# A change to a kernel

A Trainium2 kernel in raw Bass. Each change is traced through the code before it is run; then its result is given, and at the end why.

## The inputs

From the reference program:

~~~python
kernel_name = 'mk_vit_tower_cls_d2_tok_img768_r4_c0331a'
~~~

The reference program's inputs, by name, type and shape:

~~~text
x: float32 [4, 3, 64, 64]
cls_tok: float32 [1, 1, 192]
L0_tok_W0: float32 [64, 48]
L0_tok_b0: float32 [64]
L0_tok_W1: float32 [64, 192]
L0_tok_b1: float32 [64]
L0_tok_W2: float32 [64, 768]
L0_tok_b2: float32 [64]
L0_tok_Wf: float32 [192, 192]
L0_tok_bf: float32 [192]
L0_tok_idx0: int32 [4096]
L0_tok_idx1: int32 [1024]
L0_tok_idx2: int32 [256]
L0_attn_sc_token: float32 [1, 196, 192]
L0_attn_W_qkv: float32 [192, 576]
L0_attn_W_proj: float32 [192, 192]
L0_attn_b_proj: float32 [192]
L0_ffn_phi: float32 [192, 32, 32]
L0_ffn_scale: float32 [1]
L0_ffn_w1: float32 [32, 192, 768]
L0_ffn_b1: float32 [32, 768]
L0_ffn_w2: float32 [32, 768, 192]
L0_ffn_b2: float32 [32, 192]
L1_attn_w_in: float32 [576, 192]
L1_attn_b_in: float32 [576]
L1_attn_w_sf: float32 [576, 3]
L1_attn_b_sf: float32 [576]
L1_attn_h: float32 [48, 512]
L1_attn_norm_w: float32 [192]
L1_attn_w_out: float32 [192, 192]
L1_attn_b_out: float32 [192]
L1_ffn_router_w: float32 [192, 8]
L1_ffn_wi: float32 [8, 192, 768]
L1_ffn_wo: float32 [8, 768, 192]
~~~

## The kernel

This version passes the check below. Parts that the changes do not touch are left out, as marked.

~~~python
from contextlib import ExitStack
import concourse.bass as bass
from concourse import mybir
STAGES = 5
P = 128
B = 4
D = 192
DC = 2
DK = D // DC
NP_ = 256
JT = NP_ // P
TAIL = B * JT
NT = TAIL + 1
L = NP_ + 1
QUAD = 32
# ... lines 16 to 22 left out
ds = bass.ds
# ... lines 24 to 26 left out
class Core:
    def __init__(self, nc, ctx):
        self.nc, self.ctx = nc, ctx
        self.in_stage, self.stage_sems = False, []
        self.ps = ctx.enter_context(nc.psum_tensor("banks", [P, 8, 512], F32))
# ... lines 32 to 38 stand in the diff
        self.half = self.sb("half", [P, NT])
        self.rs = self.sb("rs", [P, NT])
        self.vmin = self.sb("variance_floor", [P, NT])
        self.vd = self.sb("sum_of_squares", [P, NT])
        self.ones = self.sb("ones", [P, P])
# ... lines 44 to 46 left out
        self.preload, self.preload_late = [], []
        self.s_ident = self.sem("ident_loaded")
    def sb(self, name, shape, dt=F32, ctx=None):
        return (ctx or self.ctx).enter_context(self.nc.sbuf_tensor(name, shape, dt))
    def sem(self, name):
        s = self.nc.alloc_semaphore(name=name)
        if self.in_stage:
            self.stage_sems.append(s)
        return s
# ... lines 56 to 58 left out
class Norm:
# ... lines 60 to 66 left out
        self.turned = k.sem(f"{tag}_norm_turned")
# ... lines 68 to 86 left out
    def tensor(self, pe, bank, moments_known=False):
# ... lines 88 to 96 left out
        for n, t in enumerate(self.order):
            pe.wait_ge(self.normed, n + 1)
            for c in range(DC):
                at = (t % 2) * 2 * P + c * P
                mm = pe.transpose(k.ps[0:DK, t // 2, at:at + P], k.xn[:, t, c * DK:(c + 1) * DK],
                                  k.ident[:, :])
            mm.then_inc(self.turned, 1)
def turn_rows(k, pe, turned):
    for t in range(NT):
        for c in range(DC):
            at = (t % 2) * 2 * P + c * P
            mm = pe.transpose(k.ps[0:DK, t // 2, at:at + P], k.xn[:, t, c * DK:(c + 1) * DK], k.ident[:, :])
        mm.then_inc(turned, 1)
def copy_turned(k, act, turned, xt_ready):
    for g in range((NT + 1) // 2):
# ... lines 112 to 118 stand in the diff
E_TOK = 64
G_TOK = 16
FEAT = (3, 12, 48)
ROWS = (4096, 1024, 256)
def stage_tok(k, a):
    nc, ps = k.nc, k.ps
    PAIRS_ = B // 2
    with ExitStack() as st:
        def sb(name, shape, dt=F32):
            return k.sb(name, shape, dt, st)
# ... lines 129 to 137 left out
        w1 = sb("w1", [96, 2, E_TOK])
        w2 = sb("w2", [48, G_TOK, E_TOK])
# ... lines 140 to 149 left out
        phi = Phi(k, a, sb)
# ... lines 151 to 172 left out
        with nc.Block() as block:
            @block.sync
            def _(sp):
# ... lines 176 to 178 left out
                sp.dma_start(k.ident[:, :], a["ident"]).then_inc(k.s_ident, 16)
                phi.load(sp)
                sp.dma_start(w2[:, :, :], a["tw2"]).then_inc(w_in, 16)
                sp.dma_start(w1[:, :, :], a["tw1"]).then_inc(w_in, 16)
# ... lines 183 to 190 left out
                for b in range(B):
                    sp.dma_start(k.h[QUAD * b:QUAD * b + 1, TAIL, :], a["cls"]).then_inc(cls_in, 16)
                for dst, src, loaded in k.preload:
                    sp.dma_start(dst, src).then_inc(loaded, 16)
                sp.wait_ge(cls_in, 16 * B)
                sp.wait_ge(got0b, 16 * G_TOK)
                for dst, src, loaded in k.preload_late:
                    sp.dma_start(dst, src).then_inc(loaded, 16)
            @block.gpsimd
            def _(pool):
                pool.memset(k.h[:, TAIL, :], 0.0).then_inc(cls_zero, 1)
                pool.memset(k.half[:, :], -0.5).then_inc(k.s_half, 1)
                pool.memset(k.ones[:, :], 1.0).then_inc(k.s_ones, 1)
                pool.memset(k.dense[:, :], 1.0).then_inc(k.s_dense, 1)
                pool.wait_ge(idx_in, 48)
                for j in range(2):
                    pool.indirect_dma_start(g2[:, j, :], None, a["x2"],
                                            bass.IndirectOffsetOnAxis(ap=idx2[:, j:j + 1], axis=0)
                                            ).then_inc(got2, 16)
                for j in range(8):
                    pool.indirect_dma_start(g1[:, j, :], None, a["x1"],
                                            bass.IndirectOffsetOnAxis(ap=idx1[:, j:j + 1], axis=0)
# ... lines 213 to 308 left out
            def _(act):
# ... lines 310 to 359 left out
                act.activation(y0t[:, 1, 0:2 * P], ps[0:E_TOK, embed_bank(1, 0), 0:2 * P], ACT.Identity,
                               bias=tb[:, 0:1]).then_inc(yr0a, 1)
# ... lines 362 to 390 left out
DH = D // HEADS
# ... lines 392 to 395 left out
VW = QUAD
K_TILES = ((0, P), (P, P), (2 * P, 99), (2 * P + 98, 99))
# ... lines 398 to 400 left out
def alloc_attn(k, a, st):
# ... lines 402 to 407 left out
    k.one_row = k.sb("one_row", [P, 1], F32, st)
    k.sct = k.sb("sct", [DK, DC, SC], F32, st)
# ... lines 410 to 416 stand in the diff
        (k.head_mask[:, :, :], "head_mask"), (k.sum_of_row[:, :], "sum_of_row"),
        (k.one_row[:, :], "one_row"), (k.sct[:, :, :], "sct"), (k.vt[:, :, :], "vt0"))]
# ... lines 419 to 427 left out
        mm = pe.matmul(k.ps[0:99, 5, 256:256 + D], k.sct[:, d, 97:SC], k.wv[:, d, :],
                       start=d == 0, stop=d == DC - 1)
    mm.then_inc(v3_m, 1)
def copy_shared_keys(k, act, ksc_m, v3_m, ksc_r, v3_r):
    act.wait_ge(ksc_m, HC)
    act.wait_ge(v3_m, 1)
    for c in range(HC):
        src = k.ps[:, 1 + c // 2 * 4, c % 2 * 256:c % 2 * 256 + SC]
        act.activation(k.kt[:, c, :, L:NK], bc(src, 1, B), ACT.Identity, bias=k.one_row[:, 0:1]).then_inc(ksc_r, 1)
    act.activation(k.vt[0:99, 3 * B, :].rearrange("p (h v) -> p h v", v=VW)[:, :, 0:DH],
                   k.ps[0:99, 5, 256:256 + D].rearrange("p (h v) -> p h v", v=DH), ACT.Copy).then_inc(v3_r, 1)
def stage_attn(k, a):
    nc, ps = k.nc, k.ps
    with ExitStack() as st:
        def sb(name, shape, dt=F32):
            return k.sb(name, shape, dt, st)
# ... lines 444 to 475 left out
        csum, rcls_r, otc_r, proj_c = (k.sem(f"attn_cls_{n}") for n in ("sums", "rinv", "ot", "proj"))
        next_stats, next_moments, next_floor, next_squares, next_rstd, next_normed = (
            k.sem(f"attn_next_{n}") for n in ("stats", "moments", "floor", "squares", "rstd", "normed"))
        with nc.Block() as block:
            @block.gpsimd
            def _(pool):
# ... lines 482 to 490 left out
                for n in range(CHUNKS):
                    b, c = n // HC, n % HC
                    for i in range(4):
# ... lines 494 to 499 left out
                        at = QUAD * b + 4 * c + g
# ... lines 501 to 514 left out
            def _(pe):
# ... lines 516 to 557 left out
                def scores(n, i):
# ... lines 559 to 561 left out
                    for q in range(2):
                        g = i % 2 * 2 + q
                        row = slice(QUAD * g, QUAD * (g + 1))
# ... lines 565 to 684 left out
            def _(act):
# ... lines 686 to 711 left out
                for n in range(CHUNKS):
                    for i in range(4):
# ... lines 714 to 717 left out
                        at = 2 + s % 2 * 2
# ... lines 719 to 727 left out
            def _(dve):
# ... lines 729 to 743 left out
                def negmax(n, i):
# ... lines 745 to 748 left out
                    at = QUAD * 2 * p + DH
# ... lines 750 to 826 left out
def layout_attn(i):
# ... lines 828 to 841 left out
    row = np.arange(P)
    sums = (row[:, None] == row[None, :] // QUAD * QUAD + DH).astype(np.float32)
    return {
# ... lines 845 to 849 left out
        "one_row": (row % QUAD == DH).astype(np.float32).reshape(P, 1),
    }
EX = 32
SL = 32
ES = EX * SL
HID = 768
HJ = HID // P
# ... lines 857 to 879 stand in the diff
        self.rs = sb("phi_rnorm_scaled", [P, EC])
        self.diag = sb("phi_diag", [P, EC, P])
        self.wide = k.phi_factor
        self.sq_r, self.ss_m, self.ss_r, self.ssm_r, self.rn_r, self.rs_r, self.diag_r, self.wide_m, self.wide_r = (
            k.sem(f"phi_{n}") for n in ("squares", "ss", "ss_copied", "ss_max", "rnorm", "rnorm_scaled",
# ... lines 885 to 904 stand in the diff
        act.activation(self.ss[:, :], self.k.ps[:, bank, 0:EC], ACT.Copy).then_inc(self.ss_r, 1)
    def rnorms(self, pool):
# ... lines 907 to 911 left out
        pool.tensor_tensor(self.rn[:, :], self.ssm[:, :], k.half[:, 0:EC], ALU.pow).then_inc(self.rn_r, 1)
    def diagonals(self, act):
# ... lines 914 to 918 left out
        for e in range(EC):
            act.activation(self.diag[:, e, :], k.ident[:, :], ACT.Copy, scale=self.rs[:, e:e + 1]
                           ).then_inc(self.diag_r, 1)
    def spread(self, pe, bank):
# ... lines 923 to 943 stand in the diff
def soft_dispatch(k, a, slots, cwt):
    nc, ps = k.nc, k.ps
    ORDER = [0, TAIL, *range(1, TAIL)]
# ... lines 947 to 959 stand in the diff
        ngm = sb("ngm", [P, NT])
        f0 = sb("f0", [P, NT, EX])
        se = sb("se", [P, NT, EX])
        fs = sb("fs", [P, NT, EX])
        z = sb("z", [P, NT])
        zi = sb("zi", [P, NT])
        g = sb("g", [P, NT, EX])
        stats_r, moments, vmin_r, vd_r, rstd, normed, turned, xt_r = (
            k.sem(f"soft_norm_{n}") for n in ("stats", "moments", "floor", "squares", "rstd", "normed",
                                              "turned", "xt_ready"))
        logit, me_r, ngm_r, sub, exped, f0_r = (
            k.sem(f"soft_{n}") for n in ("logits", "expert_max", "max", "shifted", "exp", "max_factor"))
        se_r, fs_r, zi_r, f_r, dw_r, cw_r, g_r = (
            k.sem(f"soft_{n}") for n in ("sums", "weighted_sums", "zinv", "f", "dw", "cw", "g"))
        cw_t, cwt_r, sl_m, sl_r, dwc_out, dwb_in = (
# ... lines 975 to 991 stand in the diff
                pool.tensor_tensor(k.rs[:, TAIL - 2:NT], k.vd[:, TAIL - 2:NT], k.half[:, TAIL - 2:NT], ALU.pow
                                   ).then_inc(rstd, 1)
                for n, t in enumerate(ORDER):
# ... lines 995 to 997 left out
                    pool.tensor_tensor(cw[:, n % 2, :].rearrange("p (e s) -> p e s", e=EX),
                                       ex[:, n % EXR, :].rearrange("p (e s) -> p e s", e=EX),
                                       bc(f0[:, t, :], 2, SL), ALU.mult).then_inc(cw_r, 1)
            @block.tensor
            def _(pe):
                def turn_x(n):
                    t, bank = ORDER[n], 4 + n % 4
                    if t in LATE:
# ... lines 1006 to 1024 stand in the diff
                    if n == 0:
# ... lines 1026 to 1028 left out
                    for e in range(EC):
                        mm = pe.transpose(ps[:, 4 + e // 4, (e % 4) * P:(e % 4 + 1) * P],
# ... lines 1031 to 1048 stand in the diff
                for n in range(1, NT):
                    turn_x(n)
# ... lines 1051 to 1064 left out
            def _(act):
                def copy_xt(n):
# ... lines 1067 to 1073 stand in the diff
                    act.wait_ge(sub, n + 1)
                    act.activation(ex[:, n % EXR, :], ex[:, n % EXR, :], ACT.Exp).then_inc(exped, 1)
                    act.wait_ge(ngm_r, n + 1)
                    act.activation(f0[:, t, :], me[:, t, :], ACT.Exp, bias=ngm[:, t:t + 1]).then_inc(f0_r, 1)
# ... lines 1078 to 1099 left out
            def _(dve):
# ... lines 1101 to 1116 left out
                def shift(n):
# ... lines 1118 to 1124 left out
                    dve.tensor_tensor(ex[:, n % EXR, :].rearrange("p (e s) -> p e s", e=EX), x,
                                      bc(me[:, t, :], 2, SL), ALU.subtract).then_inc(sub, 1)
                    dve.tensor_reduce(ngm[:, t:t + 1], me[:, t, :], AXX, ALU.max,
                                      negate=True).then_inc(ngm_r, 1)
                def weights(n):
# ... lines 1130 to 1132 left out
                    dve.tensor_reduce(se[:, t, :], e3, AXX, ALU.add).then_inc(se_r, 1)
                    dve.wait_ge(se_r, n + 1)
                    dve.wait_ge(f0_r, n + 1)
                    dve.scalar_tensor_tensor(fs[:, t, :], f0[:, t, :], 1.0, se[:, t, :], ALU.mult,
                                             ALU.mult, accum_out=z[:, t:t + 1]).then_inc(fs_r, 1)
                    dve.reciprocal(g[:, t, :], se[:, t, :]).then_inc(g_r, 1)
                    dve.wait_ge(fs_r, n + 1)
# ... lines 1140 to 1163 stand in the diff
                        shift(n + 1)
                    if n < NT:
                        weights(n)
                    for m in quarters(n):
# ... lines 1168 to 1226 stand in the diff
                        mm = pe.matmul(ps[QUAD * b:QUAD * b + 1, TAIL - 1, 0:D], cwt[:, e, at:at + 1], eo[:, b, e, :],
                                       start=e == 0, stop=e == EC - 1)
                mm.then_inc(comb_c, 1)
                for t in range(TAIL):
                    if t == TAIL - 1:
                        pe.wait_ge(added, B)
                    out = ps[:, t, 0:D]
                    col = slice(t * P, (t + 1) * P)
                    for e in range(EC):
                        mm = pe.matmul(out, cwt[:, e, col], eo[:, t // JT, e, :], start=e == 0, stop=e == EC - 1)
                    mm.then_inc(comb, 1)
# ... lines 1238 to 1267 stand in the diff
                    dve.tensor_tensor(hh, hh, ps[QUAD * b:QUAD * b + 1, TAIL - 1, 0:D],
                                      ALU.add).then_inc(added, 1)
                def moments(n, t):
                    dve.wait_ge(added, B + n)
# ... lines 1272 to 1277 left out
                def normalize(n, t):
                    dve.wait_ge(next_rstd, n + 1)
                    dve.tensor_scalar(k.xn[:, t, :], k.h[:, t, :], k.mv[:, t, 0:1], k.rs[:, t:t + 1],
                                      ALU.subtract, ALU.mult).then_inc(next_normed, 1)
                moments(0, TAIL)
                for t in range(TAIL):
                    normalize(t, TAIL if t == 0 else t - 1)
                    dve.wait_ge(comb, t + 1)
                    dve.tensor_tensor(k.h[:, t, :], k.h[:, t, :], ps[:, t, 0:D], ALU.add).then_inc(added, 1)
                    moments(t + 1, t)
                normalize(TAIL, TAIL - 1)
            @block.gpsimd
            def _(pool):
                for n, t in enumerate((TAIL, *range(TAIL))):
                    pool.wait_ge(next_veps, n + 1)
# ... lines 1293 to 1303 stand in the diff
NH = 48
CH = 4
# ... lines 1306 to 1312 left out
GP_ = HG // 2
HROWS = 2 * NG
RMS_EPS = 1e-6
class Mixer:
    def __init__(self, k, st):
        def sb(name, shape):
            return k.sb(f"hy_{name}", shape, F32, st)
# ... lines 1320 to 1324 left out
        self.hrow = sb("row", [P, L])
# ... lines 1326 to 1332 left out
    def load_x0(self, sp, g):
        for u in range(GP_):
            row = 2 * CH * (g * GP_ + u)
# ... lines 1336 to 1343 left out
def hyena_inputs(k, a, x):
    nc, ps = k.nc, k.ps
    with ExitStack() as st:
        def sb(name, shape, dt=F32):
            return k.sb(name, shape, dt, st)
# ... lines 1349 to 1361 left out
        with nc.Block() as block:
# ... lines 1363 to 1381 left out
            def _(pe):
# ... lines 1383 to 1386 left out
                def product(q):
                    if q >= 2:
                        pe.wait_ge(ur, 3 * (q - 1))
                    if q == 5:
                        pe.wait_ge(cls_r, 1)
# ... lines 1392 to 1399 stand in the diff
                        mm.then_inc(um, 1)
                def turn(q):
# ... lines 1402 to 1431 left out
            def _(act):
                copy_turned(k, act, x_turned, xt_ready)
                act.wait_ge(pad, 1)
                def bias(q):
                    if q >= 2:
                        act.wait_ge(c2, q - 1)
                    for c in range(3):
                        act.wait_ge(um, 3 * q + c + 1)
                        src = ps[0:DK, 3 * (q % 2) + c, 0:512 if c < 2 else B]
                        dst = u[:, q % 2, 2 * c:2 * c + 2, 3:3 + NP_] if c < 2 else u[:, q % 2, :, 2]
# ... lines 1442 to 1444 left out
                def turned(q):
                    dst = x.x1 if q < 4 else x.v
# ... lines 1447 to 1482 left out
def hyena_mix(k, a, x):
    nc, ps = k.nc, k.ps
# ... lines 1485 to 1488 left out
    with ExitStack() as st:
        def sb(name, shape, dt=F32):
            return k.sb(name, shape, dt, st)
# ... lines 1492 to 1512 left out
        with nc.Block() as block:
# ... lines 1514 to 1558 left out
            def _(pe):
                def cls_source(m):
# ... lines 1561 to 1563 left out
                    row = slice(QUAD * g, QUAD * g + HROWS)
# ... lines 1565 to 1704 left out
    row = np.arange(P)
# ... lines 1706 to 1720 left out
SE = 8
# ... lines 1722 to 1726 left out
DB = D - P
# ... lines 1728 to 1737 left out
class Route:
    def __init__(self, k, st):
        def sb(name, shape, dt=F32):
            return k.sb(f"route_{name}", shape, dt, st)
        self.k = k
        self.rw = sb("router_w", [DK, DC, SE])
        self.tri = sb("before", [P, P])
# ... lines 1745 to 1777 left out
        def sem(name):
            return k.sem(f"route_{name}")
        self.c_in, self.zero, self.half_r, self.cleared = (
            sem(n) for n in ("consts_loaded", "zeros_ready", "tie_floor", "scratch_clear"))
        self.stats_r, self.moments_r, self.veps_r, self.rstd, self.normed, self.turned, self.xt_r = (
            sem(n) for n in ("stats", "moments", "veps", "rstd", "normed", "turned", "xt_ready"))
        self.lg, self.rank, self.total, self.step, self.shifted, self.pexp_r = (
            sem(n) for n in ("logits", "ranks", "totals", "step", "shifted", "exp"))
# ... lines 1786 to 1793 left out
    def load(self, sp, a):
        k = self.k
        for dst, n in ((self.rw[:, :, :], "rw"), (self.tri[:, :], "before"), (self.desc[:, :, :], "desc"),
                       (self.steps[:, :, :], "steps"), (self.lower[:, :, :], "lower"),
                       (self.tile_no[:, :, :], "tile_no"), (self.place[:, :, :], "place0")):
            sp.dma_start(dst, a[n]).then_inc(self.c_in, 16)
        sp.wait_ge(self.zero, 1)
        for t in range(ST + 1):
            sp.dma_start(k.sorted_x[t * P:(t + 1) * P, :], self.zeros[:, :]).then_inc(self.cleared, 16)
        sp.dma_start(k.sorted_y[ST * P:(ST + 1) * P, :], self.zeros[:, :]).then_inc(self.cleared, 16)
    def clear(self, pool):
        pool.memset(self.zeros[:, :], 0.0).then_inc(self.zero, 1)
        pool.memset(self.eqd[:, :, :], 0.5).then_inc(self.half_r, 1)
# ... lines 1807 to 1845 left out
        k, ps = self.k, self.k.ps
# ... lines 1847 to 1885 left out
    def gpsimd(self, pool):
# ... lines 1887 to 1893 left out
        for n in range(NT):
            pool.indirect_dma_start(k.sorted_x, bass.IndirectOffsetOnAxis(ap=self.desti[:, n:n + 1], axis=0),
                                    k.xn[:, n, :], None).then_inc(self.scattered, 16)
    def tensor(self, pe):
        k, ps = self.k, self.k.ps
        def turn_x(n):
            bank = (2, 2, 3, 3, 4, 4, 5, 5, 1)[n]
# ... lines 1901 to 1904 left out
            for c in range(DC):
                at = (n % 2) * 2 * P + c * P
                mm = pe.transpose(ps[0:DK, bank, at:at + P], k.xn[:, n, c * DK:(c + 1) * DK], k.ident[:, :])
            mm.then_inc(self.turned, 1)
        def logits(n):
# ... lines 1910 to 1916 stand in the diff
        keep_busy(k, pe, 0, 6)
        pe.wait_ge(self.c_in, 112)
# ... lines 1919 to 1939 left out
        pe.matmul(ps[:, 5, 0:SE], k.ones[:, :], self.cnt[:, :], start=True, stop=True).then_inc(self.total, 1)
# ... lines 1941 to 1947 left out
    def scalar(self, act):
        k, ps = self.k, self.k.ps
        act.wait_ge(self.nmr_r, 1)
        for n in range(4):
            act.activation(k.xn[:, n, :], k.h[:, ORDER_R[n], :], ACT.Identity, bias=self.nmr[:, n:n + 1],
                           scale=self.rs[:, n:n + 1]).then_inc(self.normed_a, 1)
        for g in range((NT + 1) // 2):
# ... lines 1955 to 1961 stand in the diff
        act.activation(self.pexp[:, :, :], self.sh[:, :, :], ACT.Exp).then_inc(self.pexp_r, 1)
        act.wait_ge(self.top_r, 1)
        for n in range(NT):
            act.activation(self.diag[:, n, :], k.ident[:, :], ACT.Copy, scale=self.top[:, n:n + 1]
                           ).then_inc(self.diag_r, 1)
def stage_switch(k, a, out):
    nc, ps, route = k.nc, k.ps, k.route
    with ExitStack() as st:
        def sb(name, shape, dt=F32):
            return k.sb(name, shape, dt, st)
# ... lines 1972 to 1980 left out
        xt_m, xt_r, h_m, h_a, h_v, y_m, y_r = (
            k.sem(f"switch_{n}") for n in ("x_turned", "xt_ready", "layer1", "relu_even", "relu_odd", "layer2",
# ... lines 1983 to 1986 left out
        with nc.Block() as block:
# ... lines 1988 to 2016 left out
            def _(pe):
# ... lines 2018 to 2021 left out
                def layer1(i, r, first=False):
                    pe.wait_ge(wi_in[r], i * 16 + 16)
                    pe.wait_ge(xt_r, i * RING + r + 1)
                    if not first:
                        pe.wait_ge(h_a, i * RING + r)
                        pe.wait_ge(h_v, i * RING + r)
                    for j in range(HJ):
                        pe.matmul(ps[:, 1 + j % 2, (j // 2) * P:(j // 2 + 1) * P], wi[r][:, j * P:(j + 1) * P],
                                  xst[:, r, 0, :], start=j < 2, stop=False)
                    for j in range(HJ):
                        half = slice(j % 2 * DB, (j % 2 + 1) * DB)
                        mm = pe.matmul(ps[:, 1 + j % 2, (j // 2) * P:(j // 2 + 1) * P],
                                       wi[r][half, HID + (j // 2) * P:HID + (j // 2 + 1) * P], xst[half, r, 1, :],
                                       start=False, stop=j >= HJ - 2)
                        if j >= HJ - 2:
                            mm.then_inc(h_m, 1)
                def layer2(i, r):
                    e = pe.value_load(tei[0:1, ds(i * RING + r, 1)], min_val=0, max_val=SE - 1)
                    pe.wait_ge(h_a, i * RING + r + 1)
                    pe.wait_ge(h_v, i * RING + r + 1)
                    for j in range(HJ):
                        mm = pe.matmul(ps[:, 5 + r, 0:D], hst[:, r, j % 2, j // 2, :],
                                       k.wo[:, ds(e, 1), j, :].rearrange("p e n -> p (e n)"),
                                       start=j == 0, stop=j == HJ - 1)
                    mm.then_inc(y_m, 1)
# ... lines 2047 to 2074 left out
                for n in range(NT):
                    keep_busy(k, pe, 7, 2)
                    pe.wait_ge(gathered[n], 16)
                    at = n % 2 * D
                    last = n % 2 == 1 or n == NT - 1
# ... lines 2080 to 2083 left out
            def _(act):
                def copy_xt(i, r):
                    act.wait_ge(xt_m, i * RING + r + 1)
                    act.activation(xst[:, r, 0, :], ps[:, 0, 0:P], ACT.Copy)
                    for q in range(2):
                        ins = act.activation(xst[q * DB:(q + 1) * DB, r, 1, :], ps[0:DB, 0, P:2 * P], ACT.Copy)
# ... lines 2090 to 2135 left out
    one = np.ones
# ... lines 2137 to 2225 left out
~~~

## The check

Each version is built for the chip and then run in the instruction-level simulator with its race detector on. The run must end, and the outputs must be finite and agree with the reference within bounds. A version can fail by a data race, a semaphore race, a deadlock, NaN or inf, wrong values, a read of memory that it has not written, or a refusal by the build. The simulator fills memory that was never written with NaN and refuses most reads of bytes that still belong to an earlier tile.

## Change 1, to the kernel above

~~~diff
--- before.py
+++ after.py
@@ -32,7 +32,7 @@
         self.ident = self.sb("ident", [P, P])
         self.h = self.sb("h", [P, NT, D])
         self.xn = self.sb("xn", [P, NT, D])
-        self.xt = self.sb("xt", [DK, DC, NT * P])
+        self.xt = self.sb("xt", [P, 2, NT * P])
         self.stats = self.sb("stats", [P, NT, 6])
         self.mv = self.sb("mv", [P, NT, 2])
         self.veps = self.sb("veps", [P, NT])
@@ -112,7 +112,7 @@
         n = min(2, NT - 2 * g)
         act.wait_ge(turned, 2 * g + n)
         act.activation(
-            k.xt[:, :, 2 * g * P:(2 * g + n) * P].rearrange("p c (t q) -> p t c q", t=n),
+            k.xt[0:DK, :, 2 * g * P:(2 * g + n) * P].rearrange("p c (t q) -> p t c q", t=n),
             k.ps[0:DK, g, 0:2 * n * P].rearrange("p (t c q) -> p t c q", t=n, c=DC),
             ACT.Copy).then_inc(xt_ready, 1)
 NORM_BANKS = (NT + 1) // 2
@@ -410,7 +410,7 @@
     k.x2 = k.sb("x2", [DK, DC, B, 98], F32, st)
     k.kt = k.sb("kt", [P, HC, B, NK], F32, st)
     k.vt = k.sb("vt", [P, 3 * B + 1, HEADS * VW], F32, st)
-    k.phi_factor = k.sb("phi_factor", [DK, ES], F32, st)
+    k.phi_factor = k.sb("phi_factor", [P, ES], F32, st)
     k.s_attn_w = k.sem("attn_weights_loaded")
     k.preload += [(dst, a[n], k.s_attn_w) for dst, n in (
         (k.wq[:, :, :], "wq"), (k.wk[:, :, :], "wk"), (k.wv[:, :, :], "wv"), (k.wp[:, :, :], "wp"),
@@ -857,23 +857,34 @@
 R = P // SL
 EC = EX // R
 L2_TINY = 1e-24
+SA, SB = P, D - P
+HES = ES // 2
+PAIR_N = EX // 2
+W1N = 3 * HID
+W2N = 2 * HJ * D
+EARLY1 = 3
+EARLY2 = 2
+PRING = 4
 def alloc_soft(k, a, st):
-    k.phi = k.sb("phi", [DK, DC, ES], F32, st)
-    k.w1 = [k.sb(f"soft_w1_{r}", [DK, DC, HID], F32, st) for r in range(R)]
-    k.w2 = [k.sb(f"soft_w2_{r}", [P, HJ, D], F32, st) for r in range(R)]
+    k.phi = k.sb("phi", [P, ES + HES], F32, st)
+    k.pair_w1 = [k.sb(f"soft_pair_w1_{r}", [P, W1N], F32, st) for r in range(EARLY1)]
+    k.pair_w2 = [k.sb(f"soft_pair_w2_{r}", [P, W2N], F32, st) for r in range(EARLY2)]
     k.b1 = k.sb("soft_b1", [P, EX, HJ], F32, st)
     k.scale = k.sb("soft_scale", [P, 1], F32, st)
     k.s_phi = k.sem("soft_phi_loaded")
     k.s_phi_unit = k.sem("soft_phi_unit")
-    k.s_w = [k.sem(f"soft_w_loaded{r}") for r in range(R)]
+    k.s_w1 = [k.sem(f"soft_w1_loaded{r}") for r in range(PRING)]
+    k.s_w2 = [k.sem(f"soft_w2_loaded{r}") for r in range(PRING)]
     k.s_soft = k.sem("soft_small_loaded")
     k.preload += [(k.b1[:, :, :], a["sb1"], k.s_soft)]
-    for r in range(R):
-        k.preload_late += [(k.w1[r][:, :, :], a["sw1"][r], k.s_w[r]), (k.w2[r][:, :, :], a["sw2"][r], k.s_w[r])]
+    for r in range(EARLY1):
+        k.preload_late += [(k.pair_w1[r][:, :], a["spair1"][r], k.s_w1[r])]
+    for r in range(EARLY2):
+        k.preload_late += [(k.pair_w2[r][:, :], a["spair2"][r], k.s_w2[r])]
 class Phi:
     def __init__(self, k, a, sb):
         self.k, self.a = k, a
-        self.sq = sb("phi_squares", [DK, DC, ES])
+        self.sq = sb("phi_squares", [P, ES + HES])
         self.ss = sb("phi_ss", [P, EC])
         self.ssm = sb("phi_ss_max", [P, EC])
         self.rn = sb("phi_rnorm", [P, EC])
@@ -885,20 +896,20 @@
                                         "diag", "spread", "factor"))
     def load(self, sp):
         k = self.k
-        sp.dma_start(k.phi[:, :, :], self.a["phi"]).then_inc(k.s_phi, 16)
+        sp.dma_start(k.phi[:, :], self.a["phi"]).then_inc(k.s_phi, 16)
         sp.dma_start(k.scale[:, :], self.a["sscale"].broadcast_to([P, 1])).then_inc(k.s_phi, 16)
     def squares(self, act):
         act.wait_ge(self.k.s_phi, 32)
-        for d in range(DC):
-            act.activation(self.sq[:, d, :], self.k.phi[:, d, :], ACT.Square).then_inc(self.sq_r, 1)
+        act.activation(self.sq[:, :], self.k.phi[:, :], ACT.Square).then_inc(self.sq_r, 1)
     def column_sums(self, pe, bank):
         k = self.k
         pe.wait_ge(k.s_ones, 1)
-        pe.wait_ge(self.sq_r, DC)
+        pe.wait_ge(self.sq_r, 1)
         for e in range(EC):
-            for d in range(DC):
-                mm = pe.matmul(k.ps[:, bank, e:e + 1], self.sq[:, d, e * P:(e + 1) * P], k.ones[0:DK, 0:1],
-                               start=d == 0, stop=d == DC - 1)
+            half, at = slice(e // 4 * SB, (e // 4 + 1) * SB), ES + e % 4 * P
+            pe.matmul(k.ps[:, bank, e:e + 1], self.sq[:, e * P:(e + 1) * P], k.ones[:, 0:1], start=True, stop=False)
+            mm = pe.matmul(k.ps[:, bank, e:e + 1], self.sq[half, at:at + P], k.ones[half, 0:1],
+                           start=False, stop=True)
         mm.then_inc(self.ss_m, 1)
     def copy_sums(self, act, bank):
         act.wait_ge(self.ss_m, 1)
@@ -923,21 +934,24 @@
         k = self.k
         pe.wait_ge(self.diag_r, EC)
         for c in range(2):
-            mm = pe.matmul(k.ps[0:DK, bank + c, :], k.ones[:, 0:DK],
+            mm = pe.matmul(k.ps[:, bank + c, :], k.ones[:, :],
                            self.diag[:, 4 * c:4 * c + 4, :].rearrange("p e q -> p (e q)"), start=True, stop=True)
         mm.then_inc(self.wide_m, 1)
     def copy_factor(self, act, bank):
         act.wait_ge(self.wide_m, 1)
         for c in range(2):
-            act.activation(self.wide[:, c * 512:(c + 1) * 512], self.k.ps[0:DK, bank + c, :],
+            act.activation(self.wide[:, c * 512:(c + 1) * 512], self.k.ps[:, bank + c, :],
                            ACT.Copy).then_inc(self.wide_r, 1)
 def scale_phi(k, pool):
-    for d in range(DC):
-        pool.tensor_tensor(k.phi[:, d, :], k.phi[:, d, :], k.phi_factor[:, :], ALU.mult).then_inc(k.s_phi_unit, 1)
+    pool.tensor_tensor(k.phi[:, 0:ES], k.phi[:, 0:ES], k.phi_factor[:, :], ALU.mult).then_inc(k.s_phi_unit, 1)
+    for c in range(2):
+        half = slice(c * SB, (c + 1) * SB)
+        pool.tensor_tensor(k.phi[half, ES:ES + HES], k.phi[half, ES:ES + HES],
+                           k.phi_factor[half, c * HES:(c + 1) * HES], ALU.mult).then_inc(k.s_phi_unit, 1)
 def stage_soft(k, a):
     nc, ps = k.nc, k.ps
     with ExitStack() as st:
-        slots = k.sb("slots", [DK, DC, EX, B * SL], F32, st)
+        slots = (k.sb("slots_a", [P, EX, B * SL], F32, st), k.sb("slots_b", [P, EX // 2, B * SL], F32, st))
         cwt = k.sb("combine_t", [P, EC, NT * P], F32, st)
         soft_dispatch(k, a, slots, cwt)
         soft_experts(k, a, slots, cwt)
@@ -947,13 +961,15 @@
     LATE = (TAIL, TAIL - 2, TAIL - 1)
     DWR = 4
     EXR = 3
-    cls_rows = nc.dram_tensor("dispatch_cls", (B, ES), F32, kind="Internal").ap()
+    cls_rows = nc.dram_tensor("dispatch_cls", (B, 2, ES), F32, kind="Internal").ap()
+    slots_a, slots_b = slots
     with ExitStack() as st:
         def sb(name, shape, dt=F32):
             return k.sb(name, shape, dt, st)
         ex = sb("ex", [P, EXR, ES])
         dw = sb("dw", [P, DWR, ES])
-        dwb = sb("dwc_spread", [DK, B, ES])
+        dwb = sb("dwc_spread", [P, B, ES])
+        dwb2 = sb("dwc_spread_b", [P, B, HES])
         cw = sb("cw", [P, 2, ES])
         dwc = dw[:, DWR - 1, :]
         me = sb("me", [P, NT, EX])
@@ -975,17 +991,27 @@
             k.sem(f"soft_{n}") for n in ("cw_turned", "cwt_ready", "slots_product", "slots_ready",
                                          "cls_stored", "cls_spread"))
         def quarters(n):
-            return [] if n < 3 else [4 * ((n - 3) // 2) + 2 * ((n - 3) % 2) + q for q in range(2)]
+            if n < 3:
+                return []
+            m = 3 * ((n - 3) // 2)
+            return [m, m + 1] if (n - 3) % 2 == 0 else [m + 2]
         with nc.Block() as block:
             @block.sync
             def _(sp):
                 sp.wait_ge(dw_r, 2)
                 for b in range(B):
-                    sp.dma_start(cls_rows[b:b + 1, :], dwc[QUAD * b:QUAD * b + 1, :]).then_inc(dwc_out, 16)
-                sp.wait_ge(dwc_out, 16 * B)
+                    row = dwc[QUAD * b:QUAD * b + 1, :]
+                    sp.dma_start(cls_rows[b:b + 1, 0, :], row).then_inc(dwc_out, 16)
+                    sp.dma_start(cls_rows[b:b + 1, 1, :].rearrange("o (u e s) -> o e u s", u=2, s=SL),
+                                 row.rearrange("o (e u s) -> o e u s", u=2, s=SL)).then_inc(dwc_out, 16)
+                sp.wait_ge(dwc_out, 32 * B)
                 sp.dma_start(dwb[:, :, :], bass.AP(tensor=cls_rows.tensor, offset=0,
-                                                   ap=[[0, DK], [ES, B], [1, ES]])).then_inc(dwb_in, 16)
-                sp.wait_ge(dwb_in, 16)
+                                                   ap=[[0, P], [2 * ES, B], [1, ES]])).then_inc(dwb_in, 16)
+                for u in range(2):
+                    sp.dma_start(dwb2[u * SB:(u + 1) * SB, :, :],
+                                 bass.AP(tensor=cls_rows.tensor, offset=ES + u * HES,
+                                         ap=[[0, SB], [2 * ES, B], [1, HES]])).then_inc(dwb_in, 16)
+                sp.wait_ge(dwb_in, 48)
             @block.gpsimd
             def _(pool):
                 pool.wait_ge(vd_r, 1)
@@ -1006,19 +1032,22 @@
                         pe.wait_ge(normed, LATE.index(t) + 1)
                     if n >= 4:
                         pe.wait_ge(xt_r, n - 3)
-                    for c in range(DC):
-                        at = c * P
-                        mm = pe.transpose(ps[0:DK, bank, at:at + P], k.xn[:, t, c * DK:(c + 1) * DK], k.ident[:, :])
-                    mm.then_inc(turned, 1)
+                    pe.transpose(ps[:, bank, 0:P], k.xn[:, t, 0:SA], k.ident[:, :])
+                    pe.transpose(ps[0:SB, bank, P:2 * P], k.xn[:, t, SA:D], k.ident[:, :])
+                    pe.matmul(ps[SB:P, bank, P:2 * P], k.xn[:, t, SA:D], k.ident[:, :],
+                              start=True, stop=True).then_inc(turned, 1)
                 def logits(n):
                     t = ORDER[n]
                     pe.wait_ge(xt_r, n + 1)
                     if n >= 2:
                         pe.wait_ge(sub, n - 1)
                     for c in range(2):
-                        for d in range(DC):
-                            mm = pe.matmul(ps[:, 2 * (n % 2) + c, :], k.xt[:, d, t * P:(t + 1) * P],
-                                           k.phi[:, d, c * 512:(c + 1) * 512], start=d == 0, stop=d == DC - 1)
+                        pe.matmul(ps[:, 2 * (n % 2) + c, :], k.xt[:, 0, t * P:(t + 1) * P],
+                                  k.phi[:, c * HES:(c + 1) * HES], start=True, stop=False)
+                    for c in range(2):
+                        half = slice(c * SB, (c + 1) * SB)
+                        mm = pe.matmul(ps[:, 2 * (n % 2) + c, :], k.xt[half, 1, t * P:(t + 1) * P],
+                                       k.phi[half, ES:ES + HES], start=False, stop=True)
                     mm.then_inc(logit, 1)
                 def turn(n):
                     pe.wait_ge(cw_r, n + 1)
@@ -1031,18 +1060,26 @@
                                           cw[:, n % 2, e * P:(e + 1) * P], k.ident[:, :])
                     mm.then_inc(cw_t, 1)
                 def slot_inputs(m):
-                    b, d, c = m // 4, m % 4 // 2, m % 2
+                    b, u = m // 3, m % 3
                     pe.wait_ge(dw_r, 2 * b + 3)
                     if m < 2:
                         pe.wait_ge(xt_r, NT)
                     else:
                         pe.wait_ge(sl_r, m - 1)
                     for j in range(JT):
-                        mm = pe.matmul(ps[0:DK, 6 + m % 2, :], k.xn[:, 2 * b + j, d * DK:(d + 1) * DK],
-                                       dw[:, (2 * b + j) % DWR, c * 512:(c + 1) * 512], start=j == 0, stop=j == JT - 1)
+                        row = dw[:, (2 * b + j) % DWR, :]
+                        if u < 2:
+                            mm = pe.matmul(ps[:, 6 + m % 2, :], k.xn[:, 2 * b + j, 0:SA], row[:, u * HES:(u + 1) * HES],
+                                           start=j == 0, stop=j == JT - 1)
+                        else:
+                            for q in range(2):
+                                mm = pe.matmul(ps[q * SB:(q + 1) * SB, 6 + m % 2, :].rearrange("p (e s) -> p e s", s=SL),
+                                               k.xn[:, 2 * b + j, SA:D],
+                                               row.rearrange("p (e u s) -> p u e s", u=2, s=SL)[:, q, :, :],
+                                               start=j == 0, stop=j == JT - 1)
                     mm.then_inc(sl_m, 1)
                 keep_busy(k, pe, 2, 4)
-                pe.wait_ge(k.s_phi_unit, DC)
+                pe.wait_ge(k.s_phi_unit, 3)
                 turn_x(0)
                 keep_busy(k, pe, 2, 4)
                 logits(0)
@@ -1067,7 +1104,7 @@
                     t, bank = ORDER[n], 4 + n % 4
                     act.wait_ge(turned, n + 1)
                     act.activation(k.xt[:, :, t * P:(t + 1) * P],
-                                   ps[0:DK, bank, 0:2 * P].rearrange("p (c q) -> p c q", c=DC),
+                                   ps[:, bank, 0:2 * P].rearrange("p (c q) -> p c q", c=2),
                                    ACT.Copy).then_inc(xt_r, 1)
                 def exps(n):
                     t = ORDER[n]
@@ -1140,24 +1177,24 @@
                     dve.reciprocal(zi[:, t:t + 1], z[:, t:t + 1]).then_inc(zi_r, 1)
                     dve.wait_ge(g_r, n + 1)
                     if t == DWR - 1:
-                        dve.wait_ge(dwc_out, 16 * B)
+                        dve.wait_ge(dwc_out, 32 * B)
                     if n >= 1 + DWR:
-                        dve.wait_ge(sl_m, 4 * ((t - DWR) // 2) + 4)
+                        dve.wait_ge(sl_m, 3 * ((t - DWR) // 2) + 3)
                     dst = dwc if t == TAIL else dw[:, t % DWR, :]
                     dve.tensor_tensor(dst.rearrange("p (e s) -> p e s", e=EX), e3,
                                       bc(g[:, t, :], 2, SL), ALU.mult).then_inc(dw_r, 1)
                 def copy_slots(m):
-                    b, d, c = m // 4, m % 4 // 2, m % 2
+                    b, u = m // 3, m % 3
                     dve.wait_ge(sl_m, m + 1)
-                    dve.wait_ge(dwb_in, 16)
+                    dve.wait_ge(dwb_in, 48)
                     dve.wait_ge(xt_r, NT)
                     at = TAIL * P + QUAD * b
-                    dve.scalar_tensor_tensor(
-                        slots[:, d, c * 16:(c + 1) * 16, b * SL:(b + 1) * SL],
-                        dwb[:, b, c * 512:(c + 1) * 512].rearrange("p (e s) -> p e s", e=16),
-                        k.xt[:, d, at:at + 1],
-                        ps[0:DK, 6 + m % 2, :].rearrange("p (e s) -> p e s", e=16),
-                        ALU.mult, ALU.add).then_inc(sl_r, 1)
+                    col = slice(b * SL, (b + 1) * SL)
+                    dst = slots_a[:, u * 16:(u + 1) * 16, col] if u < 2 else slots_b[:, :, col]
+                    cls = dwb[:, b, u * HES:(u + 1) * HES] if u < 2 else dwb2[:, b, :]
+                    dve.scalar_tensor_tensor(dst, cls.rearrange("p (e s) -> p e s", s=SL), k.xt[:, u // 2, at:at + 1],
+                                             ps[:, 6 + m % 2, :].rearrange("p (e s) -> p e s", s=SL),
+                                             ALU.mult, ALU.add).then_inc(sl_r, 1)
                 shift(0)
                 for n in range(NT + 2):
                     if n + 1 < NT:
@@ -1168,59 +1205,77 @@
                         copy_slots(m)
 def soft_experts(k, a, slots, cwt):
     nc, ps = k.nc, k.ps
+    slots_a, slots_b = slots
     with ExitStack() as st:
-        hid = k.sb("hid", [P, 2, HJ, P], F32, st)
+        pair_w1 = k.pair_w1 + [k.sb(f"soft_pair_w1_{r}", [P, W1N], F32, st) for r in range(EARLY1, PRING)]
+        pair_w2 = k.pair_w2 + [k.sb(f"soft_pair_w2_{r}", [P, W2N], F32, st) for r in range(EARLY2, PRING)]
+        hid = k.sb("hid", [P, 2, 2, HJ, P], F32, st)
         eo = k.sb("eo", [P, B, EC, D], F32, st)
         b2 = k.sb("b2_rows", [P, EC, D], F32, st)
         b2_in = k.sem("soft_b2_loaded")
-        l1, gelu, l2, eo_r, used, comb, comb_c, added = (
-            k.sem(f"soft_{n}") for n in ("layer1", "gelu", "layer2", "eo_ready", "weights_used",
-                                         "combined", "combined_cls", "h_added"))
+        l1, gelu, l2, eo_r, comb, comb_c, added = (
+            k.sem(f"soft_{n}") for n in ("layer1", "gelu", "layer2", "eo_ready", "combined", "combined_cls",
+                                         "h_added"))
         next_stats, next_moments, next_veps, next_rstd, next_normed = (
             k.sem(f"soft_next_{n}") for n in ("stats", "moments", "veps", "rstd", "normed"))
-        FREE = R * B
+        def hidden(p, q, j):
+            bank = 3 * (p % 2) + (2 * q if j < 4 else 1)
+            at = j * P if j < 4 else (2 * q + j - 4) * P
+            return ps[:, bank, at:at + P]
         with nc.Block() as block:
             @block.sync
             def _(sp):
+                def load(p):
+                    sp.dma_start(pair_w1[p % PRING][:, :], a["spair1"][p]).then_inc(k.s_w1[p % PRING], 16)
+                def load2(p):
+                    sp.dma_start(pair_w2[p % PRING][:, :], a["spair2"][p]).then_inc(k.s_w2[p % PRING], 16)
+                load2(2)
+                load(3)
+                load2(3)
                 for r in range(R):
                     sp.dma_start(b2[SL * r:SL * (r + 1), :, :],
                                  bass.AP(tensor=a["sb2"].tensor, offset=r * D, ap=[[0, SL], [R * D, EC], [1, D]])
                                  ).then_inc(b2_in, 16)
-                with sp.Fori(1, EC) as i:
-                    for r in range(R):
-                        sp.wait_ge(l2, (i - 1) * R + r + 1)
-                        sp.dma_start(k.w1[r][:, :, :], a["sw1"][ds(i * R + r, 1)]).then_inc(k.s_w[r], 16)
-                        sp.dma_start(k.w2[r][:, :, :], a["sw2"][ds(i * R + r, 1)]).then_inc(k.s_w[r], 16)
+                for p in range(PRING, PAIR_N):
+                    sp.wait_ge(l1, 3 * (p - PRING) + 3)
+                    load(p)
+                    sp.wait_ge(l2, 2 * (p - PRING) + 2)
+                    load2(p)
             @block.tensor
             def _(pe):
-                def layer1(i, r):
-                    pe.wait_ge(k.s_w[r], i * 32 + 32)
-                    for j in range(HJ):
-                        for d in range(DC):
-                            rhs = slots[:, d, ds(i * R + r, 1), :].rearrange("p e n -> p (e n)")
-                            mm = pe.matmul(ps[:, 2 * (r % 2) + j // 3, (j % 3) * P:(j % 3 + 1) * P],
-                                           k.w1[r][:, d, j * P:(j + 1) * P], rhs,
-                                           start=d == 0, stop=d == DC - 1)
-                        if j % 3 == 2:
-                            mm.then_inc(l1, 1)
-                def layer2(i, r):
-                    pe.wait_ge(eo_r, (i * R + r) * B + B)
-                    for j in range(HJ):
-                        if j % 3 == 0:
-                            pe.wait_ge(gelu, (i * R + r) * 2 + j // 3 + 1)
-                        mm = pe.matmul(ps[:, 4 + r, 0:D], hid[:, r % 2, j, :], k.w2[r][:, j, :],
-                                       start=j == 0, stop=j == HJ - 1)
-                    mm.then_inc(l2, 1)
-                layer1(0, 0)
-                with pe.Fori(0, EC - 1) as i:
-                    for r in range(R):
-                        layer1(i + (r + 1) // R, (r + 1) % R)
-                        layer2(i, r)
-                for r in range(R):
-                    if r < R - 1:
-                        layer1(EC - 1, r + 1)
-                    layer2(EC - 1, r)
-                pe.wait_ge(eo_r, FREE + EX * B)
+                def layer1(p):
+                    w = pair_w1[p % PRING]
+                    pe.wait_ge(k.s_w1[p % PRING], 16 * (p // PRING) + 16)
+                    for q in range(2):
+                        for j in range(HJ):
+                            pe.matmul(hidden(p, q, j), w[:, q * HID + j * P:q * HID + (j + 1) * P],
+                                      slots_a[:, 2 * p + q, :], start=(q, j) in ((0, 0), (0, 4), (1, 0)), stop=False)
+                    for step, (je, jo) in enumerate(((4, 0), (5, 1), (0, 4), (1, 5), (2, 2), (3, 3))):
+                        for q, j in ((0, je), (1, jo)):
+                            half = slice(q * SB, (q + 1) * SB)
+                            last = (q, j) in ((1, 5), (0, 3), (1, 3))
+                            mm = pe.matmul(hidden(p, q, j), w[half, 2 * HID + j * P:2 * HID + (j + 1) * P],
+                                           slots_b[half, p, :], start=False, stop=last)
+                            if last:
+                                mm.then_inc(l1, 1)
+                def layer2(p):
+                    w = pair_w2[p % PRING]
+                    pe.wait_ge(k.s_w2[p % PRING], 16 * (p // PRING) + 16)
+                    for q in range(2):
+                        if p >= 1:
+                            pe.wait_ge(eo_r, (2 * p + q - 1) * B)
+                        pe.wait_ge(gelu, 2 * p + q + 1)
+                        for j in range(HJ):
+                            at = (q * HJ + j) * D
+                            mm = pe.matmul(ps[:, 6 + q, 0:D], hid[:, p % 2, q, j, :], w[:, at:at + D],
+                                           start=j == 0, stop=j == HJ - 1)
+                        mm.then_inc(l2, 1)
+                layer1(0)
+                for p in range(PAIR_N):
+                    if p + 1 < PAIR_N:
+                        layer1(p + 1)
+                    layer2(p)
+                pe.wait_ge(eo_r, EX * B)
                 for e in range(EC):
                     for b in range(B):
                         at = TAIL * P + QUAD * b
@@ -1238,30 +1293,28 @@
             @block.scalar
             def _(act):
                 act.wait_ge(k.s_soft, 16)
-                with act.Fori(0, EC) as i:
-                    for r in range(R):
-                        for j in range(HJ):
-                            if j % 3 == 0:
-                                act.wait_ge(l1, (i * R + r) * 2 + j // 3 + 1)
-                            ins = act.activation(
-                                hid[:, r % 2, j, :],
-                                ps[:, 2 * (r % 2) + j // 3, (j % 3) * P:(j % 3 + 1) * P], ACT.Gelu,
-                                bias=k.b1[:, ds(i * R + r, 1), j])
-                            if j % 3 == 2:
-                                ins.then_inc(gelu, 1)
+                def units(p, q, js):
+                    for j in js:
+                        ins = act.activation(hid[:, p % 2, q, j, :], hidden(p, q, j), ACT.Gelu,
+                                             bias=k.b1[:, 2 * p + q, j:j + 1])
+                    return ins
+                for p in range(PAIR_N):
+                    act.wait_ge(l1, 3 * p + 1)
+                    units(p, 0, (4, 5))
+                    units(p, 1, (4, 5))
+                    act.wait_ge(l1, 3 * p + 2)
+                    units(p, 0, range(4)).then_inc(gelu, 1)
+                    act.wait_ge(l1, 3 * p + 3)
+                    units(p, 1, range(4)).then_inc(gelu, 1)
             @block.vector
             def _(dve):
-                dve.sem_inc(eo_r, FREE)
                 dve.wait_ge(b2_in, 16 * R)
-                with dve.Fori(0, EC) as i:
-                    for r in range(R):
-                        dve.wait_ge(l2, i * R + r + 1)
-                        for b in range(B):
-                            dve.tensor_tensor(
-                                eo[SL * r:SL * (r + 1), b, ds(i, 1), :].rearrange("p e d -> p (e d)"),
-                                ps[SL * b:SL * (b + 1), 4 + r, 0:D],
-                                b2[SL * r:SL * (r + 1), ds(i, 1), :].rearrange("p e d -> p (e d)"),
-                                ALU.add).then_inc(eo_r, 1)
+                for e in range(EX):
+                    r, i = e % R, e // R
+                    dve.wait_ge(l2, e + 1)
+                    for b in range(B):
+                        dve.tensor_tensor(eo[SL * r:SL * (r + 1), b, i, :], ps[SL * b:SL * (b + 1), 6 + e % 2, 0:D],
+                                          b2[SL * r:SL * (r + 1), i, :], ALU.add).then_inc(eo_r, 1)
                 dve.wait_ge(comb_c, 1)
                 for b in range(B):
                     hh = k.h[QUAD * b:QUAD * b + 1, TAIL, :]
@@ -1293,11 +1346,15 @@
                     pool.tensor_tensor(k.rs[:, t:t + 1], k.veps[:, t:t + 1], k.half[:, t:t + 1], ALU.pow
                                        ).then_inc(next_rstd, 1)
 def layout_soft(i):
+    import numpy as np
+    phi = i["L0_ffn_phi"].reshape(D, ES)
+    w1 = i["L0_ffn_w1"]
+    w2 = i["L0_ffn_w2"].reshape(EX, HJ, P, D).transpose(0, 2, 1, 3).reshape(EX, P, HJ * D)
     return {
-        "phi": i["L0_ffn_phi"].reshape(DC, DK, ES).transpose(1, 0, 2),
+        "phi": np.concatenate([phi[:SA], np.concatenate([phi[SA:, :HES], phi[SA:, HES:]], 0)], 1),
         "sscale": i["L0_ffn_scale"].reshape(1, 1),
-        "sw1": i["L0_ffn_w1"].reshape(EX, DC, DK, HID).transpose(0, 2, 1, 3),
-        "sw2": i["L0_ffn_w2"].reshape(EX, HJ, P, D).transpose(0, 2, 1, 3),
+        "spair1": np.concatenate([w1[0::2, :SA], w1[1::2, :SA], np.concatenate([w1[0::2, SA:], w1[1::2, SA:]], 1)], 2),
+        "spair2": np.concatenate([w2[0::2], w2[1::2]], 2),
         "sb1": i["L0_ffn_b1"].reshape(EX, HJ, P).transpose(2, 0, 1),
         "sb2": i["L0_ffn_b2"],
     }
@@ -1392,8 +1449,8 @@
                     for c in range(3):
                         n = 512 if c < 2 else B
                         for d in range(DC):
-                            rhs = (k.xt[:, d, c * 512:(c + 1) * 512] if c < 2
-                                   else k.xt[:, d, TAIL * P:NT * P:QUAD])
+                            rhs = (k.xt[0:DK, d, c * 512:(c + 1) * 512] if c < 2
+                                   else k.xt[0:DK, d, TAIL * P:NT * P:QUAD])
                             mm = pe.matmul(ps[0:DK, 3 * (q % 2) + c, 0:n],
                                            win[:, d, q * DK:(q + 1) * DK], rhs,
                                            start=d == 0, stop=d == DC - 1)
@@ -1910,7 +1967,7 @@
             if n % 2 == 0:
                 pe.wait_ge(self.xt_r, n // 2 + 1)
             for d in range(DC):
-                mm = pe.matmul(ps[:, 6, n * SE:(n + 1) * SE], k.xt[:, d, n * P:(n + 1) * P], self.rw[:, d, :],
+                mm = pe.matmul(ps[:, 6, n * SE:(n + 1) * SE], k.xt[0:DK, d, n * P:(n + 1) * P], self.rw[:, d, :],
                                start=d == 0, stop=d == DC - 1)
             if n == NT - 1:
                 mm.then_inc(self.lg, 1)
@@ -1955,7 +2012,7 @@
             n = min(2, NT - 2 * g)
             act.wait_ge(self.turned, 2 * g + n)
             act.activation(
-                k.xt[:, :, 2 * g * P:(2 * g + n) * P].rearrange("p c (t q) -> p t c q", t=n),
+                k.xt[0:DK, :, 2 * g * P:(2 * g + n) * P].rearrange("p c (t q) -> p t c q", t=n),
                 ps[0:DK, (2, 3, 4, 5, 1)[g], 0:2 * n * P].rearrange("p (t c q) -> p t c q", t=n, c=DC),
                 ACT.Copy).then_inc(self.xt_r, 1)
         act.wait_ge(self.shifted, 1)
~~~

### Trace

1. Hunks in order.
- `k.xt` goes from 96 to 128 partitions. `copy_turned`, the hyena `product`, the route logits and the route copy now slice `0:DK`.
- `phi_factor` becomes [P, ES]. `phi` and `phi_squares` become [P, 1536].
- `pair_w1` (3 early) and `pair_w2` (2 early) come in, with `s_w1` and `s_w2` (4 each).
- Phi squares, column sums, spread and scaling are rewritten; `s_phi_unit` reaches 3.
- `slots` splits into a and b. `cls_rows` doubles, `dwb2` is new, and `dwc_out` totals 128 and `dwb_in` 48.
- `quarters`, `turn_x`, `logits`, `slot_inputs`, `copy_xt` and `copy_slots` change; banks 0-7.
- The experts are unrolled in pairs: banks 0-5 hold hidden, 6-7 layer 2; `l1`, `gelu`, `l2` and `eo_r` are recounted. The layouts change to match.

2. Phi layout. `phi[:SA]` is [128,1024]. The tail stack is [64,512] over [64,512], joined on axis 1, giving [128,1536]. Column sums at e=0 read `sq[:,0:128]` and then `sq[0:64,1024:1152]`. At e=5 they read columns 640:768 and then `sq[64:128,1152:1280]`, which holds original columns 640:768. Each column's start and accumulate are adjacent, so the next start's bit clear loses no data. One `sq_r` increment meets `wait_ge(self.sq_r, 1)`.

3. Spread. `ones[:, :]` as lhsT has M=128, and each output fills a 512-column bank. `scale_phi` multiplies half c by factor columns c*512, matching the stack. Increments are 1+2=3, and the PE waits for 3. The caller that orders `wide_r` before it is left out; `wide_r` still counts 2.

4. `turn_x`. Do all bytes read by `copy_xt` get written? Columns 0:128 are filled by a full transpose. Columns 128:256 are filled by a transpose to partitions 0:64 and an identity matmul to 64:128 (K=128, M=64, N=128). The matmul's start clears bits only in quadrants 2 and 3 of the bank, and nothing accumulates there. Thus `xt[:,1,:]` holds features 128..191 twice, and the one increment on the last instruction covers all three because PE matmuls complete in order.

5. `logits`. The two starts go to banks 2(n%2) and +1. The half products use rows 0:64 into the first and rows 64:128 into the second. The Trainium skill's PSUM page makes different row tiles dangerous only in one bank; these differ. Values: c=1 pairs `xt[64:128,1]` with phi features 128.. of columns 512.., which is correct.

6. Class rows. The sync queue issues 8 DMAs, 128 in all, and waits `32 * B`=128. The second row is stored (u,e,s) from (e,u,s). `dwb` uses offset 0, stride 2048. `dwb2` halves use offsets 1024 and 1536 with the same stride, 512 elements. Three DMAs give 48. The DVE overwrites `dwc` at t=3 only after `dwc_out` 128.

7. `quarters`: n=3 gives 0,1; n=4: 2; n=5: 3,4; n=6: 5; n=9: 9,10; n=10: 11. That is twelve. Could the ring wait deadlock? At n=5, t=4 waits `sl_m` 3, and copies 0..2 at n=3 and n=4 already needed it. At n=7, t=6 waits 6, met by m=5 at n=6. At n=8, t=7 waits 6 again. Slot m waits `sl_r` m-1, so m-2 has left its bank. The PE loop calling `slot_inputs` is partly left out.

8. `slot_inputs` u=2. Both q groups are open in one bank: does q=1's start erase q=0's bits? Output partitions are 0:64 and 64:128, and clearing is per written quadrant, so the groups are independent. The rhs is [128,16,32] with expert 2e+q. `copy_slots` uses `xt[:, u//2]`, index 1 for u=2, duplicated on both halves. Shapes are [128,16,32] throughout.

9. `layer1(p)`. For p=0: bank 0 holds q0 j0-3, bank 2 q1 j0-3, bank 1 the four j4-5 blocks at 0,128,256,384. Starts are (0,0),(0,4),(1,0), each first in its bank; (1,4) finds clear bits and overwrites. The last writes are (1,5),(0,3),(1,3), giving `l1` 3p+1, 3p+2, 3p+3.

10. Row-tile order there by bank: 1,2,1,2,0,1,0,1,0,2,0,2, rows alternating low and high. Can (0,5) in bank 1 overlap (1,4) in bank 1? (1,1) uses the same high rows, starts after (0,5), and streams the same 128 columns before (1,4) can use those rows. Adjacent pairs never share a bank. This closes by row occupancy.

11. ACT reads bank 1 after 3p+1 while the PE writes banks 0 and 2, then bank 0 after 3p+2, bank 2 after 3p+3. `gelu` becomes 2p+1 and 2p+2. `layer1(2)` reuses banks 0-2 after `layer2(0)`, which waited `gelu` 2. `hid[p%2]` reuse at p=2 waits `l1` 7, which follows `layer2(0)` on the PE in order. At p=15 no `layer1` remains, and `layer2(15)` waits gelu 31 and 32.

12. `layer2` at p=1, q=0 waits `eo_r` 4 (expert 0 left bank 6); q=1 waits 8 (expert 1 left bank 7). At p=15: 116 and 120. The removed `sem_inc(eo_r, FREE)` is matched by the final wait `EX * B`=128, before combine uses bank 7.

13. Weights. `load(4)` waits `l1` 3 and targets slot 0; the PE waits 32. `load(15)` waits `l1` 36. `load2(p)` waits `l2` 2(p-4)+2. Preloads cover w1 0-2 and w2 0-1, and the queue issues `load2(2)`, `load(3)`, `load2(3)`. Each slot has one DMA in flight, so its semaphore is unambiguous. `spair1` third block and `at = (q * HJ + j) * D` agree with the layouts.

14. Space in experts, bytes: ident 512, ones 512, h 6912, xn 6912, xt 9216 make 24064. phi 6144, weights 4*9216+4*9216=73728, b1 768: 104704. Slots 24576 and cwt 36864: 166144. hid 12288, eo 24576, b2 6144: 209152. Stats, mv and the row vectors add under 500. Against about 208 KiB about 3 KiB remains for `dense` and other left-out buffers, so the fit is not decided here. Dispatch: 77056+61440+61440 plus 5760 is 205696, lower.

15. Any other readers of `k.xt` and the rest of the attention body are left out. The printed reading sites outside the soft stage, the hyena `product` and the route logits, are sliced to `0:DK`.

16. Weighing: no printed line fails. The riskiest new access is the shared bank 1 in `layer1`, closed by the start list and `last = (q, j) in ((1, 5), (0, 3), (1, 3))`. The remaining risk is SBUF space in the experts or an unseen `xt` reader, either of which would be a build refusal. The forecast is a pass.

Verdict before the run: it passes the check (chance of passing: 77 in 100).

### Result

The version failed with a data race.

~~~text
PsumBankConflict: PSUM bank conflict (core 0): PE WRITE(banks) and the earlier PE WRITE(banks) both use PSUM bank 5, partitions 0-31, and nothing orders them: the earlier instruction is PE instruction #8 and engine PE is only synchronized with PE instructions through #0. PSUM collision: two Tensor Engine matmuls from different row tiles (stationary operands at SBUF partitions 0 and 64, tiling mode 64x128) write the same PSUM bank quadrant (partitions 0-127 and 0-127) without ordering. The PE array runs different row tiles of one tiling mode concurrently; on trn2 this is NRT error 1004 (PSUM_COLLISION) at 4 or more fp32 columns per matmul and silently wrong sums at 1-2 columns.
Prior Instruction I-245 :  PE Matmult out=[dt.float32@banks_set+2563:[[4096, 128], [1, 1]]] in=[dt.float32@ones_set:[[128, 64], [1, 1]], dt.float32@phi_squares_set+1408:[[1536, 64], [1, 128]]] start_tensor_calc=False stop_tensor_calc=True tile_size=(64, 128) tile_position=(0, 0) 
Current Instruction I-247 :  PE Matmult out=[dt.float32@banks_set+2564:[[4096, 128], [1, 1]]] in=[dt.float32@ones_set+8192:[[128, 64], [1, 1]], dt.float32@phi_squares_set+99328:[[1536, 64], [1, 128]]] start_tensor_calc=False stop_tensor_calc=True tile_size=(64, 128) tile_position=(64, 0) 
~~~

## Trying a fix

The message sets PE matmuls I-245 and I-247 against each other in bank 5. Their outputs, 2563 and 2564, are columns 3 and 4 (5*512=2560), so they are the tail products of `column_sums` at e=3 and e=4. The change's `half` moves at e=4 from partitions 0:64 to 64:128, so the row tile changes in one bank. Only the full-row product of e=4 lies between, with no wait. A repair can complete e=3's product before the high tile starts; column e=3's `mm` can signal `ss_m`, moving the final count to 2. One wait suffices, since each tile's four products are consecutive. The same slip stands in `layer1`: (0,5) low, then (1,4) high, in bank 3*(p%2)+1. The intervening (1,1) proves no completion, so a semaphore is added there too.

~~~diff
--- before.py
+++ after.py
@@ -911,7 +911,10 @@
             mm = pe.matmul(k.ps[:, bank, e:e + 1], self.sq[half, at:at + P], k.ones[half, 0:1],
                            start=False, stop=True)
+            if e == 3:
+                mm.then_inc(self.ss_m, 1)
+                pe.wait_ge(self.ss_m, 1)
         mm.then_inc(self.ss_m, 1)
     def copy_sums(self, act, bank):
-        act.wait_ge(self.ss_m, 1)
+        act.wait_ge(self.ss_m, 2)
         act.activation(self.ss[:, :], self.k.ps[:, bank, 0:EC], ACT.Copy).then_inc(self.ss_r, 1)
     def rnorms(self, pool):
@@ -1214,4 +1217,5 @@
         b2 = k.sb("b2_rows", [P, EC, D], F32, st)
         b2_in = k.sem("soft_b2_loaded")
+        low_done = k.sem("soft_low_rows_done")
         l1, gelu, l2, eo_r, comb, comb_c, added = (
             k.sem(f"soft_{n}") for n in ("layer1", "gelu", "layer2", "eo_ready", "combined", "combined_cls",
@@ -1255,6 +1259,10 @@
                             half = slice(q * SB, (q + 1) * SB)
                             last = (q, j) in ((1, 5), (0, 3), (1, 3))
+                            if (q, j) == (1, 4):
+                                pe.wait_ge(low_done, p + 1)
                             mm = pe.matmul(hidden(p, q, j), w[half, 2 * HID + j * P:2 * HID + (j + 1) * P],
                                            slots_b[half, p, :], start=False, stop=last)
+                            if (q, j) == (0, 5):
+                                mm.then_inc(low_done, 1)
                             if last:
                                 mm.then_inc(l1, 1)
~~~

Both row-tile changes within a bank now wait for the last low-row product. `ss_m` reaches 1, then 2, and ACT waits for 2. `low_done` reaches p+1 at (0,5), before (1,4) waits for it, so neither wait can deadlock. Reuse of bank 1 or 4 two pairs later is already ordered through `gelu`. One semaphore is added and no SBUF. The risk is an unseen fault later in the rewritten stages, or a left-out reader of `ss_m` or `k.xt`. Chance of passing: 80 in 100.

The patched version failed with a data race.

~~~text
RaceCondition: Serialization hazard (Pool instruction with Q7 core 4 reading SBUF partitions 64-79 then Pool instruction with Q7 core 0 reading SBUF partitions 64-79): the earlier instruction is Pool instruction #57 and engine Pool is only synchronized with Pool instructions through #54 when the current instruction issues; two Q7 cores both reading, or both writing, the same 16 SBUF partitions at the same time can corrupt data and hang the Pool engine (seen on trn2 hardware). Make the Pool engine wait for the earlier instruction's completion before it issues the current one.
Earlier instruction:
I-502 :  PL TensorTensor wait:S[attn_k_ready]>=1 out=[dt.float32@phi_set:[[1536, 128], [1, 1024]]] in=[dt.float32@phi_set:[[1536, 128], [1, 1024]], dt.float32@phi_factor_set:[[1024, 128], [1, 1024]]] op=AluOpType.mult  update:S[soft_phi_unit]++1
Current instruction:
[cut]
~~~

### A second try, on top of the first

The bank fault is gone; this is another fault that it hid. The earlier instruction, I-502, Pool #57, is the 128-partition multiply of `phi[:, 0:ES]` in `scale_phi`, where core 4 reads partitions 64-79. The current one is cut, but core 0 reading 64-79 fits only the change's c=1 multiply, since Q7 cores are counted from the operand's start partition, here 64. The c=0 multiply starts at 0 and keeps the same cores. Pool is synchronized only through #54, so nothing completes #57 first. Pool needs to wait for the full multiply before c=1. It also needs a wait after c=1, because a later full-width Pool instruction, likely in left-out lines, would meet the reverse overlap. `s_phi_unit` already counts these three instructions and serves both waits.

~~~diff
--- before.py
+++ after.py
@@ -950,6 +950,8 @@
     for c in range(2):
         half = slice(c * SB, (c + 1) * SB)
+        pool.wait_ge(k.s_phi_unit, c + 1)
         pool.tensor_tensor(k.phi[half, ES:ES + HES], k.phi[half, ES:ES + HES],
                            k.phi_factor[half, c * HES:(c + 1) * HES], ALU.mult).then_inc(k.s_phi_unit, 1)
+    pool.wait_ge(k.s_phi_unit, 3)
 def stage_soft(k, a):
     nc, ps = k.nc, k.ps
~~~

Pool now waits for 1, 2 and 3 in turn, each supplied by its own preceding instruction, so no wait can deadlock. The total stays 3, as the PE expects. The c=1 multiply is alone on partitions 64-127, and the last wait protects whatever Pool runs next. No memory or semaphore is added. What remains is a fault in the dispatch or expert stages, which may not have run yet, or a left-out reader. Chance of passing: 77 in 100.

The patched version passed the check.

The run confirms that the version passes; it was not run on a chip. The bank and core faults are cured. No run tested alone the `low_done` wait in `layer1`. In `scale_phi` the wait before c=0 is more order than needed: that multiply keeps the core mapping of the full one, so their overlap is given up. The final wait for 3 rests on a guess at left-out Pool lines.

## Why change 1 failed

For PSUM, the Trainium skill's page on it states the deciding rule: different row tiles may not access one bank at the same time, and software must synchronize them. Disjoint columns do not help. Before the change every product in `column_sums` used 96 rows from partition 0, so the row tile never changed.

Chip harm of the first fault is unclear. Measured collisions at 1-2 columns gave silently wrong sums, and these matmuls have one column. However, a full-K product is issued between the two, and it is not established whether that keeps them apart.

The second fault has another rule. A Pool compute instruction counts its Q7 cores from its operand's start partition, and issue order does not hold one core back for another. Two cores both reading, or both writing, the same 16 partitions at once are a real hazard on trn2. The old `scale_phi` multiplied partitions 0-95 from partition 0 both times, so each core kept its own partitions.

The trace in hindsight. Step 2 is where the forecast first went wrong. It noted `sq[0:64,...]` and `sq[64:128,...]` and asked only whether a start loses data, never the row-tile question that step 5 asked of `logits`.

Step 3 missed the second fault. It checked the values and the count of 3 in `scale_phi`, but not the start partition of each Pool operand.

Step 10 does not close its case. In `layer1`, (0,5) on low rows and (1,4) on high rows share a bank with no wait, and "row occupancy" is a timing guess, not an order. Step 16 repeated it by citing the start list and `last`, which order nothing. Its "no printed line fails" is false too: the printed lines of `column_sums` and `scale_phi` are the ones that the two messages report. No run reached a verdict on the `layer1` lines without a wait; the patched version orders them with `low_done`.

Step 14 left the space open; the builds settled it.

To carry over. When a change splits work into halves on partitions 0-63 and 64-127, list the start partition of every operand in issue order. Two TensorE row tiles of one tiling mode that write the same PSUM bank quadrant need a wait or an explicit drain, or separate banks, even when their columns are disjoint. Two Pool instructions whose start partitions put different Q7 cores both reading, or both writing, the same 16 partitions need a wait or an explicit drain between them.
